# A change to a kernel

A Trainium2 kernel in raw Bass. Each change is traced through the code before it is run; then its result is given, and at the end why.

## The inputs

From the reference program:

~~~python
kernel_name = 'mk_xattn_ffn_d1_seqx_r2_837a37'
~~~

The reference program's inputs, by name, type and shape:

~~~text
x: float32 [4, 1024, 1024]
ctx_1024: float32 [4, 1024, 512]
L0_xattn_in_proj_w: float32 [1024, 512]
L0_xattn_conv_w: float32 [1024, 4]
L0_xattn_conv_b: float32 [1024]
L0_xattn_x_proj_w: float32 [64, 1024]
L0_xattn_dt_proj_w: float32 [1024, 32]
L0_xattn_dt_proj_b: float32 [1024]
L0_xattn_A_log: float32 [1024, 16]
L0_xattn_D: float32 [1024]
L0_ffn_switch_w: float32 [8, 1048576]
L0_ffn_switch_b: float32 [8]
L0_ffn_w1: float32 [8, 64, 64]
L0_ffn_b1: float32 [8, 64]
L0_ffn_w2: float32 [8, 64, 64]
L0_ffn_b2: float32 [8, 64]
L0_ffn_w3: float32 [1024, 1024]
L0_ffn_b3: float32 [1024]
~~~

## The kernel

This version passes the check below. Parts that the changes do not touch are left out, as marked.

~~~python
from contextlib import ExitStack
import concourse.bass as bass
from concourse import mybir
F32 = mybir.dt.float32
U32 = mybir.dt.uint32
ALU = mybir.AluOpType
ACT = mybir.ActivationFunctionType
AX = mybir.AxisListType
P = 128
NB, L, DI, DM = 4, 1024, 1024, 512
T = 512
TH = L // T
TB = T // P
J = DI // P
N = 16
DR = 32
DC = 4
E = 8
HD = 64
DK = DM // P
EPS = 1e-5
# ... lines 22 to 24 left out
SWL = DI // SD
QD = 512
NQ = DI // QD
RA = 4
RH = 3
SLOTS = PAIRS
STEPS = TH * J
ALL = NB * STEPS
AHEAD = 10
UR = 10
PE_PAIRS = range(1, 6)
# ... lines 36 to 41 stand in the diff
def on_pe(g, n):
    return g < STEPS and n // 2 in PE_PAIRS
def product_bank(g, n):
    return (F1, M0, M1)[(N * g + n) % 3] if g < STEPS else (M0, M1)[n % 2]
class Schedule:
    def __init__(self):
        self.slots = [[[] for _ in range(STEPS * SLOTS if b < NB else TAIL)] for b in range(NB + 1)]
        rows = []
        for b in range(NB):
            self.scan(b, rows)
        for b in range(1, NB):
            self.forward(b, rows)
        for b in range(NB):
# ... lines 55 to 67 stand in the diff
                for what, *args in slot:
                    for name, bank in self.banks(b, what, args):
                        self.use[(b, *name)] = (bank, uses[bank])
                        uses[bank] += 1
    def add(self, b, t, *what):
        self.slots[b][t].append(what)
    def scan(self, b, rows):
        for st in range(STEPS):
            t, g = SLOTS * st, STEPS * b + st
            if st % J == J - 1 and 0 < g < ALL - AHEAD + 1:
                self.add(b, t, "in_proj", st - 1)
            if g + 1 < ALL:
# ... lines 80 to 218 left out
def build(nc, x, ctxT, w_inT, conv_w, conv_b, x_projT, dt_projT, dt_b, A_log, D, sw, sw_b,
# ... lines 220 to 222 left out
    with ExitStack() as ctx:
# ... lines 224 to 226 left out
        def sem(name, start=0):
            s = ctx.enter_context(nc.semaphore(name))
            counts.append((s, 1 + start))
            return s
# ... lines 231 to 235 left out
        xpw = sb("xpw", [P, J, DR + 2 * N])
        dtw = sb("dtw", [P, DI])
        cw = sb("cw", [P, J, DC])
        cb = sb("cb", [P, J])
        Dv = sb("Dv", [P, J])
        Av = sb("Av", [P, J * N])
        b1c = sb("b1c", [P, E])
        b2c = sb("b2c", [P, E])
        b3c = sb("b3c", [P, J])
        swb = sb("swb", [P, E])
        ctxs = sb("ctxs", [P, DK, T])
        win = sb("win", [P, 2, DK, P])
# ... lines 248 to 253 left out
        Bb = sb("Bb", [P, N, T])
        Cb = sb("Cb", [P, N, T])
# ... lines 256 to 265 left out
        mv1 = sb("mv1", [P, J, 2])
# ... lines 267 to 269 left out
        bst = sb("bst", [P, 2, 6])
# ... lines 271 to 279 left out
        w1s = sb("w1s", [P, 2, HD])
        w2s = sb("w2s", [P, HD])
        b1s = sb("b1s", [P, 1])
        b2s = sb("b2s", [P, 1])
        xT = sb("xT", [P, J, T])
        hs = sb("hs", [P, 2, T])
        w3h = sb("w3h", [P, J, QD])
        res = sb("res", [P, 2, QD])
        bcs = dtw[P - 2 * N:P, 0:T]
        w12 = hs[:].rearrange("p i (e f) -> p i e f", e=E)
# ... lines 290 to 295 stand in the diff
        tail_rows = [ctxs[:].rearrange("p (r k) t -> p r (k t)", r=2)[:, i] for i in range(2)] \
            + [Bb[:, 0:8, :].rearrange("p (r n) t -> p r (n t)", r=4)[:, i] for i in range(4)]
        hs_tail = sww[:, 1].rearrange("p e d -> p (e d)").rearrange("p (i t) -> p i t", i=2)
        w3_tail = Cb[:, 0:J, :]
        xT_tail = u[:, UR - J:UR, :]
        wt = sww[:, 0].rearrange("p e s -> p (e s)")[:, 0:E * HD].rearrange("p (e f) -> p e f", e=E)
# ... lines 302 to 308 stand in the diff
        bc_loaded = [sem(f"bc_loaded{q}") for q in range(PAIRS)]
        xz_loaded = sem("xz_loaded")
        xt_loaded = sem("xt_loaded")
# ... lines 312 to 325 left out
        a_ready = sem("a_ready")
        evac = [sem(f"evac{s}") for s in range(8)]
        xin_done = sem("xin_done", start=1)
# ... lines 329 to 333 left out
        conv_step = sem("conv_step")
        u_done = sem("u_done")
# ... lines 336 to 340 left out
        du_done = sem("du_done")
# ... lines 342 to 347 left out
        duB_done = sem("duB_done")
# ... lines 349 to 357 left out
        ln1_step = sem("ln1_step")
        ln1_rs = sem("ln1_rs")
        ln1_done = sem("ln1_done")
        row_free = [sem(f"row_free{p}") for p in (0, 1)]
# ... lines 362 to 371 left out
        sel_step = sem("sel_step")
        renorm_done = sem("renorm_done")
        tr_done = sem("tr_done")
# ... lines 375 to 381 stand in the diff
        nc.all_engine_barrier()
        block = ctx.enter_context(nc.Block())
        def turns(slot):
# ... lines 385 to 389 left out
        def count(b, *name):
            return PLAN.use[(b, *name)][1]
        def last_step(b, st, what):
            return count(b, what, st - 1) + 1 if st else count(b - 1, what, STEPS - 1) + 1
# ... lines 394 to 445 left out
        def _(sync):
            e = sync
            def load_row(p, src):
                e.dma_start(row[:, p, :], src.rearrange("o p d -> p (o d)")).then_inc(row_loaded[p], 16)
            def load_win(G, j):
                e.dma_start(win[:, G % 2], w_inT[j]) \
                    .then_inc(win_loaded[G % 2], 16)
            def load_ctx(b, th):
                e.dma_start(ctxs[:], ctxT[b:b + 1, :, th * T:(th + 1) * T]
                            .rearrange("o (k p) t -> p (o k) t", p=P)).then_inc(ctx_loaded, 16)
            def load_bc(c, q):
                for i, dst in ((N, Cb),) if on_pe(J * c, 2 * q) else ((0, Bb), (N, Cb)):
                    e.dma_start(dst[:, 2 * q:2 * q + 2, :], bc_d[c:c + 1, i + 2 * q:i + 2 * q + 2, :]
                                .rearrange("o n t -> (o n) t").partition_broadcast(P)).then_inc(bc_loaded[q], 16)
            def load_xz(b, th, j):
# ... lines 461 to 505 stand in the diff
                    e.wait_ge(row_free[i % 2], 1 + ln1_fills(i - 2))
                if what == "logits":
                    e.wait_ge(sw_used, 1 + sw_index(b, k, SWL - 1) + 1)
                    if k >= TB:
                        e.wait_ge(tr_done, 1 + 2 * turn_index(b, 0, k - TB) + 2)
                if what == "turn":
                    e.wait_ge(tr_done, 1 + 2 * turn_index(b, 1, k) + 2)
            def load_x1(dst, done, b, k):
                e.wait_ge(x1_stored, 1 + 16 * (STEPS * (b + 1) if k >= TB else STEPS * b + J))
                e.dma_start(dst, x1_d[b:b + 1, k * P:(k + 1) * P, :].rearrange("o p d -> p (o d)")).then_inc(done, 16)
# ... lines 516 to 522 left out
            def slot(b, t):
# ... lines 524 to 530 left out
                if b < NB:
                    th, j = divmod(st, J)
                    if q == 5 and g + AHEAD + 1 < ALL:
                        e.wait_ge(xin_done, 1 + g + AHEAD + 1)
                        load_win(g + AHEAD + 1, (g + AHEAD + 1) % J)
                    more = c + 1 < NB * TH
                    if q == 0 and j == J - 1 and more:
                        e.wait_ge(evac[S], 1 + count(b, "x_proj", th) + 1)
# ... lines 539 to 543 left out
                    if q == 6:
                        e.wait_ge(x1_stored, 1 + 16 * g)
                        e.dma_start(xt[:], x[b:b + 1, th * T:(th + 1) * T, j * P:(j + 1) * P]
                                    .rearrange("o (k p) e -> p (o k) e", p=P)).then_inc(xt_loaded, 16)
                    if q == 7 and g + 1 < ALL:
                        e.wait_ge(zT_done, 1 + g + 1)
                        load_xz(*chunk_block(g + 1))
                    if q == 7 and j == J - 3 and b + 1 < NB:
                        e.wait_ge(xin_done, 1 + g + AHEAD + 2)
                        load_ctx(b + 1, th)
# ... lines 554 to 560 stand in the diff
                        else:
                            load_x1(row[:, i % 2, :], row_loaded[i % 2], logit_batch(b, k) if a[0] == "logits" else b - 1, k)
                    elif what == "tail_row":
                        k = a[0]
                        if k >= 2:
                            e.wait_ge(duB_done, 1 + vec_index(ALL - 1, 2 * (k - 1)))
                        load_x1(tail_rows[k], tail_row_loaded[k], NB - 1, TB + 2 + k if k < 2 else k - 2)
                    elif what == "sw_load":
                        k, i = a
                        m = SWL * (k % TB) + i
                        ring = RING_B if k < TB else RING_A if b < NB else RING_T
                        if m >= ring:
                            e.wait_ge(sw_used, 1 + sw_index(b, k, i) - ring + 1)
# ... lines 574 to 582 left out
                        elif m < RING_B + 4 + PAIRS:
                            e.wait_ge(prod_done, 1 + 1 + PAIRS * (ALL - 1) + m - RING_B - 4 + 1)
                        else:
                            n = N // 2 + 2 * (m - RING_B - 4 - PAIRS + 1)
                            e.wait_ge(duB_done, 1 + vec_index(ALL - 1, n))
                        dst, done, _ = sw_tile(b, k, i)
                        e.dma_start(dst, sw[k * P:(k + 1) * P, i]).then_inc(done, 16)
# ... lines 590 to 598 left out
                    elif what == "w3_load":
# ... lines 600 to 604 left out
                        dst, done, _ = w3_of(b, uu, dh, c)
# ... lines 606 to 614 left out
                    elif what == "tile_out":
# ... lines 616 to 618 left out
                        e.wait_ge(evac[bank_of(b, "tile", uu, dh, k)], 1 + count(b, "tile", uu, dh, k) + 1)
# ... lines 620 to 625 left out
        def _(pool):
# ... lines 627 to 630 left out
                            pattern=[[-1, P]], channel_multiplier=1).then_inc(ident_step, 1)
            e.wait_ge(masks, 1 + MASKS)
            def ln1_rstd(b):
# ... lines 634 to 640 stand in the diff
                e.tensor_copy(cw9[:, :, i, i:HL], cw[:, :, 0:HL - i]).then_inc(edge_step, 1)
            e.wait_ge(edge_step, 1 + 1 + HL)
            def edges(b):
# ... lines 644 to 646 left out
                e.tensor_tensor(edge9[:], cw9[:], halo[:].unsqueeze(2).broadcast_to([P, J, HL, HL]), ALU.mult) \
# ... lines 648 to 653 left out
                e.tensor_tensor(edge[:], edge[:], cb[:].unsqueeze(2).broadcast_to([P, J, HL]), ALU.add) \
                    .then_inc(edge_done, 1)
            def du_of(g, delta_ready):
                e.wait_ge(evac[S], delta_ready)
                e.wait_ge(du_done, 1 + g)
                e.wait_ge(du_turned, 1 + min(g, STEPS))
                e.tensor_tensor(du_s[:], delta[:, g % 2, :], u[:, g % UR, :], ALU.mult).then_inc(du_s_done, 1)
# ... lines 661 to 667 stand in the diff
                if late(b, t, 3):
                    e.wait_ge(xt_loaded, 1 + 16 * g)
                    e.wait_ge(yg_done, 1 + g)
                    e.tensor_tensor(xt[:], szT[:], xt[:], ALU.add).then_inc(x1_done, 1)
                if b < NB:
                    th, j = divmod(st, J)
                    s = 2 * (q % RH)
                    e.wait_ge(h_done, 1 + N * g + 2 * q + 2)
                    if th == 0:
                        e.tensor_copy(state[:, j * N + 2 * q:j * N + 2 * q + 2], h[:, s:s + 2, T - 1]) \
# ... lines 678 to 682 left out
                    e.tensor_tensor(h[:, s:s + 2, :], h[:, s:s + 2, :], Cb[:, 2 * q:2 * q + 2, :],
                                    ALU.mult).then_inc(prod_done, 1)
# ... lines 685 to 688 left out
                for what, *a in PLAN.slots[b][t]:
                    if what == "rstd":
# ... lines 691 to 698 left out
                        e.tensor_tensor(nm2[:, p, k:k + 1], mv[:, 2:3], r2[:, p, k:k + 1], ALU.mult).then_inc(nm_done, 1)
# ... lines 700 to 703 left out
        def _(pe):
            e = pe
            def in_proj(loads, par, bank, wait):
                e.wait_ge(win_loaded[par], 1 + 16 * loads)
                e.wait_ge(evac[bank], 1 + wait)
                for k in range(DK):
                    mm = e.matmul(dense[:, bank, :], win[:, par, k, :], ctxs[:, k, :],
                                  start=(k == 0), stop=(k == DK - 1))
                mm.then_inc(xin_done, 1)
            def x_proj(c, th, wait):
                e.wait_ge(u_done, 1 + J * (c + 1))
                e.wait_ge(evac[S], 1 + wait)
                x_proj_part(c, range(J // 2))
            def x_proj_part(c, blocks):
                for k in blocks:
                    mm = e.matmul(dense[0:DR + 2 * N, S, :], xpw[:, k, :], u[:, (J * c + k) % UR, :],
                                  start=(k == 0), stop=(k == J - 1))
                    if k == J - 1:
                        mm.then_inc(xdbl_done, 1)
            def before_softplus(c, j, wait):
                e.wait_ge(dtrows_done, 1 + c + 1)
                e.wait_ge(evac[S], 1 + wait)
                e.matmul(dense[:, S, :], dtw[0:DR + 1, j * P:(j + 1) * P], dtaug[:], start=True, stop=True) \
                    .then_inc(v_done, 1)
            def turn_du(g):
                e.wait_ge(du_s_done, 1 + g + 1)
                e.wait_ge(duT_done, 1 + g)
                for k in range(TB):
                    mm = e.transpose(dense[:, F0, k * P:(k + 1) * P], du_s[:, k * P:(k + 1) * P], ident[:])
                mm.then_inc(du_turned, 1)
            def turn_b(c, rows_copied):
                e.wait_ge(evac[S], 1 + rows_copied)
                for k in range(TB):
                    mm = e.transpose(dense[:, F2, k * N:(k + 1) * N], bcs[0:N, k * P:(k + 1) * P],
                                     ident[P - 2 * N:P - N, P - 2 * N:P - N])
                mm.then_inc(b_turned, 1)
            def times_b(g, n):
# ... lines 741 to 743 left out
                if N * g + n >= 3:
                    e.wait_ge(h_done, 1 + bank_free(g, n))
                for k in range(TB):
                    mm = e.matmul(dense[:, product_bank(g, n), k * P:(k + 1) * P], duT[:, g % 2, k, :],
                                  Bb[:, n, k * P:(k + 1) * P], start=True, stop=True)
                mm.then_inc(duB_pe_done, 1)
            def sum_pair(g, q):
                e.wait_ge(prod_done, 1 + 1 + PAIRS * g + q + 1)
                for i in (0, 1):
                    for k in range(TB):
                        mm = e.matmul(yT[:, k, :], h[:, 2 * (q % RH) + i, k * P:(k + 1) * P], ident[:],
# ... lines 755 to 774 stand in the diff
                g, c = STEPS * b + st, TH * b + st // J
                th, j = divmod(st, J)
                if b == 0:
                    if q == 1 and j == J - 1 and g + 1 < STEPS:
                        turn_b(c + 1, count(b, "x_proj", th) + 1)
# ... lines 780 to 782 left out
                for what, *a in PLAN.slots[b][t]:
                    name = (what, *a)
                    if what == "logit_sum":
                        e.wait_ge(lgr_done, 1 + 2 * b)
                        e.wait_ge(evac[F0], 1 + count(b, *name))
                        for k in (0, 1):
                            mm = e.matmul(dense[:, F0, 0:E], ones[:], lgr[:, k, :], start=(k == 0), stop=(k == 1))
                        mm.then_inc(lg_done, 1)
                    elif what == "turn":
                        uu, k, i = a
                        bank = bank_of(b, *name)
                        if uu == 0:
                            e.wait_ge(norm_done, 1 + f_index(b - 1, TB + k) + 1)
                            rows = row_of(b, "logits", TB + k)[0]
                        else:
                            e.wait_ge(renorm_done, 1 + TB * (b - 1) + k + 1)
                            rows = row_of(b, "turn", k)[0]
                        e.wait_ge(evac[bank], 1 + count(b, *name))
                        for n in range(J // 2):
                            d = (J // 2) * i + n
                            mm = e.transpose(dense[:, bank, n * P:(n + 1) * P], rows[:, d * P:(d + 1) * P], ident[:])
                        mm.then_inc(tr_done, 1)
                    elif what == "hidden":
                        uu, hp = a
                        if hp == 0:
                            e.wait_ge(sel_step, 1 + 9 * b)
                            for i in (0, 1):
                                last = ("turn", uu, TB - 1, i)
                                e.wait_ge(evac[bank_of(b, *last)], 1 + count(b, *last) + 1)
                        for i in (0, 1):
                            bank = bank_of(b, *name, i)
                            e.wait_ge(evac[bank], 1 + count(b, *name, i))
                            e.matmul(dense[:, bank, :], w1s[HD * i:HD * i + HD].rearrange("p k f -> p (k f)"),
                                     xT_of(b, uu)[HD * i:HD * i + HD, hp, :], start=True, stop=True).then_inc(hid_done, 1)
                    elif what == "expert_out":
                        uu, hp = a
                        bank = bank_of(b, *name)
                        for i in (0, 1):
                            made = ("hidden", uu, hp, i)
                            e.wait_ge(evac[bank_of(b, *made)], 1 + count(b, *made) + 1)
                        e.wait_ge(evac[bank], 1 + count(b, *name))
                        for i in (0, 1):
                            mm = e.matmul(dense[HD * i:HD * i + HD, bank, :], w2s[:], hs_of(b, hp)[:, i, :],
                                          start=True, stop=True)
                        mm.then_inc(o_done, 1)
                    elif what == "in_proj":
# ... lines 829 to 835 stand in the diff
                        x_proj_part(c + 1, range(J // 2, J))
                    elif what == "zT":
                        e.wait_ge(zn_done, 1 + g + 1)
                        e.wait_ge(evac[S], 1 + count(b, *name))
                        for k in range(TB):
                            mm = e.transpose(dense[:, S, k * P:(k + 1) * P], xz[:, k * P:(k + 1) * P], ident[:])
                        mm.then_inc(zT_done, 1)
                    elif what == "v":
                        bo, th2, j2 = chunk_block(g + 1)
                        before_softplus(TH * bo + th2, j2, count(b, *name))
                if b == 0 and 2 * q + 4 < N and on_pe(g, 2 * q + 4):
# ... lines 847 to 861 left out
                for what, *a in PLAN.slots[b][t]:
                    if what == "logit":
# ... lines 864 to 868 left out
                        if first:
                            e.wait_ge(evac[F2], 1 + count(b, "logits", k // TB))
                        weights, loaded, value = sw_tile(b, k, i)
                        e.wait_ge(loaded, value)
                        rows = row_of(b, "logits", k)[0]
                        for n in range(SD // 32):
                            lo = i * SD + 32 * n
                            mm = e.matmul(dense[32 * n:32 * n + 32, F2, 0:32 * E], rows[:, lo:lo + 32],
                                          weights[:, :, 32 * n:32 * n + 32],
                                          start=first, stop=(k % TB == TB - 1 and i == SWL - 1))
                        mm.then_inc(sw_used, 1)
                    elif what == "tile":
                        uu, dh, k, part = a
                        bank = bank_of(b, "tile", uu, dh, k)
                        w3, loaded, value = w3_of(b, uu, dh, part)
                        if part == 0:
                            if dh == 0 and k == 0:
                                last = ("expert_out", uu, J - 1)
                                e.wait_ge(evac[bank_of(b, *last)], 1 + count(b, *last) + 1)
                            e.wait_ge(evac[bank], 1 + count(b, "tile", uu, dh, k))
                            for n in range(QD // P):
                                column = QD // P * dh + n
                                e.matmul(dense[:, bank, n * P:(n + 1) * P], b3c[:, column:column + 1].broadcast_to([P, P]),
                                         ident[:], is_transpose=True, start=(n == 0), stop=False, skip_group_check=True)
                        e.wait_ge(loaded, value)
                        for d in range(J // W3C * part, J // W3C * (part + 1)):
                            mm = e.matmul(dense[:, bank, :], xT_of(b, uu)[:, d, k * P:(k + 1) * P], w3[:, d, :],
                                          start=False, stop=(d == J - 1), skip_group_check=True)
                        mm.then_inc(part_done, 1)
            turns(slot)
# ... lines 899 to 909 stand in the diff
                    e.activation(u[:, G % UR, :], dense[:, bank, :], ACT.Identity, scale=cw[:, j, HL:DC],
                                 bias=cb[:, j:j + 1]).then_inc(first_tap, 1)
                else:
                    if j == 0:
                        e.wait_ge(edge_done, 1 + batch + 1)
                    for i in range(HL):
                        a = e.activation(u[:, G % UR, i:i + 1], dense[:, bank, i:i + 1], ACT.Identity,
                                         scale=cw[:, j, HL:DC], bias=edge[:, j, i:i + 1])
                    a.then_inc(col_done, 1)
                    e.activation(u[:, G % UR, HL:T], dense[:, bank, HL:T], ACT.Identity, scale=cw[:, j, HL:DC],
                                 bias=cb[:, j:j + 1]).then_inc(first_tap, 1)
            def silu_u(G, bank, evacs):
                e.wait_ge(evac[bank], 1 + evacs)
                e.activation(u[:, G % UR, :], u[:, G % UR, :], ACT.Silu).then_inc(u_done, 1)
            def split_rows(c):
                e.wait_ge(xdbl_done, 1 + c + 1)
                e.wait_ge(bc_stored, 1 + 16 * c)
                e.copy(dtaug[0:DR], dense[0:DR, S, :]).then_inc(dtrows_done, 1)
                e.copy(bcs, dense[DR:DR + 2 * N, S, :]).then_inc(evac[S], 1)
            def softplus_a(g, p):
                e.wait_ge(v_done, 1 + g + 1)
                e.activation(delta[:, p, :], dense[:, S, :], ACT.Abs).then_inc(sp_step, 1)
                e.wait_ge(sp_step, 1 + 3 * g + 1)
                e.activation(delta[:, p, :], delta[:, p, :], ACT.Exp, scale=-1.0).then_inc(sp_step, 1)
# ... lines 934 to 940 left out
            def copy_duT(g):
                e.wait_ge(du_turned, 1 + g + 1)
                if g >= 2:
                    e.wait_ge(duB_pe_done, 1 + pe_index(g - 1, 0))
                e.copy(duT[:, g % 2].rearrange("p k e -> p (k e)"), dense[:, F0, :]).then_inc(duT_done, 1)
# ... lines 946 to 960 stand in the diff
            def slot(b, t):
                st, q = divmod(t, SLOTS)
                g, c = STEPS * b + st, TH * b + st // J
                G = g - 1 + AHEAD
                if b < NB and late(b, t, 0) and st % J == J - 1 and c + 1 < NB * TH:
                    split_rows(c + 1)
                if b < NB and late(b, t, conv_slot(st)) and G < ALL:
                    e.wait_ge(du_s_done, 1 + g)
                    tap_one(G, S, *chunk_block(G))
                if b < NB:
                    th, j = divmod(st, J)
# ... lines 972 to 978 stand in the diff
                            e.wait_ge(h_done, 1 + i - RA + 1)
                        e.activation(dA[:, i % RA, :], delta[:, st % 2, :], ACT.Exp,
                                     scale=Av[:, j * N + n:j * N + n + 1]).then_inc(dA_done, 1)
# ... lines 982 to 987 left out
                    if q == SLOTS - 1 and g + 1 < ALL:
# ... lines 989 to 991 left out
                    if q == 4 and g + 1 < ALL:
                        e.wait_ge(du_s_done, 1 + g)
                        softplus_a(g + 1, (st + 1) % 2)
# ... lines 995 to 1001 stand in the diff
                            .then_inc(evac[S], 1)
                        exp_ln_table()
                for what, *a in PLAN.slots[b][t]:
                    if what == "norm":
                        k = a[0]
                        lb = logit_batch(b, k)
                        rows = row_of(b, "logits", k)[0]
                        e.wait_ge(nm_done, 1 + f_index(lb, k) + 1)
                        e.activation(rows, rows, ACT.Identity, scale=r2[:, lb % 2, k:k + 1],
                                     bias=nm2[:, lb % 2, k:k + 1]).then_inc(norm_done, 1)
                    elif what == "pexp":
# ... lines 1013 to 1015 left out
                    elif what == "renorm":
                        k = a[0]
                        rows, loaded, value = row_of(b, "turn", k)
# ... lines 1019 to 1021 left out
                    elif what == "turned":
                        uu, k, i = a
                        bank = bank_of(b, "turn", *a)
# ... lines 1025 to 1029 left out
                        e.copy(xT_of(b, uu)[:, (J // 2) * i:(J // 2) * (i + 1), k * P:(k + 1) * P],
                               dense[:, bank, :].rearrange("p (d t) -> p d t", t=P)).then_inc(evac[bank], 1)
                    elif what == "gelu":
# ... lines 1033 to 1037 left out
                        for i in (0, 1):
                            bank = bank_of(b, "hidden", uu, hp, i)
                            e.wait_ge(hid_done, 1 + 2 * n + i + 1)
                            e.activation(hs_of(b, hp)[:, i, :], dense[:, bank, :], ACT.Gelu, bias=b1s[:]) \
                                .then_inc(evac[bank], 1)
# ... lines 1043 to 1046 left out
        def _(dve):
# ... lines 1048 to 1050 left out
            e.memset(dtaug[DR:DR + 1], 1.0).then_inc(masks, 1)
            for i in range(E):
                e.memset(iota[:, i:i + 1], float(i)).then_inc(set_up, 1)
            e.wait_ge(ident_step, 3)
            e.wait_ge(set_up, 1 + E)
            e.tensor_copy(diag[:], ident[:, 0:32]).then_inc(set_up, 1)
# ... lines 1057 to 1064 stand in the diff
                s = HL - k
                i = e.scalar_tensor_tensor(out=u[:, G % UR, s:T], in0=dense[:, bank, 0:T - s], scalar=cw[:, j, k:k + 1],
                                           in1=u[:, G % UR, s:T], op0=ALU.mult, op1=ALU.add)
                if k:
                    i.then_inc(conv_step, 1)
                else:
                    i.then_inc(evac[bank], 1)
            def ln1_stats(b, k, fill):
                p = fill % 2
                n = 3 * J * b + 3 * k
                e.wait_ge(row_loaded[p], 1 + 16 * (fill // 2 + 1))
                e.bn_stats(bst[:, 0, :], row[:, p, 0:T]).then_inc(ln1_step, 1)
                e.bn_stats(bst[:, 1, :], row[:, p, T:DI]).then_inc(row_free[p], 1)
                e.wait_ge(ln1_step, 1 + n + 1)
                e.wait_ge(row_free[p], 1 + ln1_fills(fill))
                e.bn_aggr(mv1[:, k, :], bst[:].rearrange("p a b -> p (a b)")).then_inc(ln1_step, 1)
                e.wait_ge(ln1_step, 1 + n + 2)
                e.tensor_scalar(mv1[:, k, 1:2], mv1[:, k, 1:2], EPS, None, ALU.add).then_inc(ln1_step, 1)
                e.wait_ge(ln1_step, 1 + n + 3)
            def ln1_shift(b):
                e.wait_ge(ln1_rs, 1 + b + 1)
                e.scalar_tensor_tensor(out=nm1[:], in0=mv1[:, :, 0], scalar=-1.0, in1=r1[:], op0=ALU.mult,
                                       op1=ALU.mult).then_inc(ln1_done, 1)
                e.wait_ge(ln1_done, 1 + b + 1)
            def softplus_c(g, p, waits):
                e.wait_ge(sp_step, 1 + 3 * g + 3)
# ... lines 1091 to 1104 stand in the diff
                    e.wait_ge(duB_pe_done, 1 + pe_index(J * c - 1, n + 1))
                e.tensor_tensor(Bb[:, n, :].rearrange("p (k t) -> p k t", k=TB), ident[:].unsqueeze(1).broadcast_to([P, TB, P]),
                                dense[:, F2, 0:TB * N].rearrange("p (k n) -> p k n", k=TB)[:, :, n:n + 1]
                                .broadcast_to([P, TB, P]), ALU.mult).then_inc(diag_done, 1)
            for n in range(N):
                if on_pe(0, n):
                    diagonal_b(0, n)
            def slot(b, t):
# ... lines 1113 to 1118 stand in the diff
                    e.tensor_tensor(szT[:], yT[:], szT[:], ALU.mult).then_inc(yg_done, 1)
                for what, *a in PLAN.slots[b][t]:
                    if what == "stats":
                        k = a[0]
                        f = f_index(logit_batch(b, k), k)
                        rows, loaded, value = row_of(b, "logits", k)
                        e.wait_ge(loaded, value)
                        for i in (0, 1):
                            e.bn_stats(bst[:, i, :], rows[:, i * T:(i + 1) * T]).then_inc(mv_step, 1)
                        e.wait_ge(mv_step, 1 + 5 * f + 2)
                        e.wait_ge(nm_done, 1 + f)
                        e.bn_aggr(mv[:, 0:2], bst[:].rearrange("p a b -> p (a b)")).then_inc(mv_step, 1)
                        e.wait_ge(mv_step, 1 + 5 * f + 3)
                        e.tensor_scalar(mv[:, 1:2], mv[:, 1:2], EPS, None, ALU.add).then_inc(mv_step, 1)
                        e.tensor_scalar(mv[:, 2:3], mv[:, 0:1], -1.0, None, ALU.mult).then_inc(mv_step, 1)
                    elif what == "diagonal":
# ... lines 1135 to 1137 left out
                        e.tensor_tensor(lgm[:], dense[:, F2, 0:32 * E].rearrange("p (e i) -> p e i", i=32),
                                        diag[:].unsqueeze(1).broadcast_to([P, E, 32]), ALU.mult) \
                            .then_inc(evac[F2], 1)
                        e.wait_ge(evac[F2], 1 + before + 1)
# ... lines 1142 to 1147 left out
                    elif what == "out_add":
                        uu, hp = a
                        bank = bank_of(b, "expert_out", uu, hp)
                        xo = xT_of(b, uu)
                        e.wait_ge(o_done, 1 + 2 * J * (b - 1) + J * uu + hp + 1)
                        e.scalar_tensor_tensor(out=xo[:, hp, :], in0=dense[:, bank, :], scalar=b2s[:], in1=xo[:, hp, :],
                                               op0=ALU.add, op1=ALU.add).then_inc(evac[bank], 1)
                    elif what == "tile_out":
                        uu, dh, k = a
                        bank = bank_of(b, "tile", uu, dh, k)
# ... lines 1158 to 1160 left out
                        e.tensor_tensor(res[:, n % 2], dense[:, bank, :], res[:, n % 2], ALU.add) \
                            .then_inc(evac[bank], 1)
                    elif what == "ln1_stats":
                        ln1_stats(b + 1, a[0], PLAN.fill[(b, "ln1", a[0])])
                    elif what == "ln1_shift":
                        ln1_shift(b + 1)
                if b == NB:
                    return
                def times_b(g, n):
                    e.wait_ge(du_done, 1 + g + 1)
                    if N * g + n >= 3:
                        e.wait_ge(h_done, 1 + bank_free(g, n))
# ... lines 1173 to 1178 stand in the diff
                conv = late(b, t, conv_slot(st)) and G < ALL
                if conv:
                    e.wait_ge(first_tap, 1 + G + 1)
                    tap(G, 2, jc, S)
                for n in (2 * q, 2 * q + 1):
# ... lines 1184 to 1187 left out
                    e.wait_ge(dA_done, 1 + N * g + n + 1)
# ... lines 1189 to 1213 left out
            def route1(b, before):
                r = 5 * (b - 1)
                e.wait_ge(lg_done, 1 + b)
                e.tensor_tensor(rt[:, 0, :], dense[:, F0, 0:E], swb[:], ALU.add).then_inc(evac[F0], 1)
# ... lines 1218 to 1300 left out
~~~

## The check

Each version is built for the chip and then run in the instruction-level simulator with its race detector on. The run must end, and the outputs must be finite and agree with the reference within bounds. A version can fail by a data race, a semaphore race, a deadlock, NaN or inf, wrong values, a read of memory that it has not written, or a refusal by the build. The simulator fills memory that was never written with NaN and refuses most reads of bytes that still belong to an earlier tile.

## Change 1, to the kernel above

~~~diff
--- before.py
+++ after.py
@@ -36,6 +36,7 @@
 TAIL = 240
 W3C = 4
 RING_A, RING_B, RING_T = 8, 3, 19
+FIRST_S = 2
 S, F0, F1, F2, YT, DU, M0, M1 = 0, 1, 2, 3, 4, 5, 6, 7
 def conv_slot(st):
     return 2 if st % J == J - 1 else 1
@@ -55,13 +56,13 @@
             self.logits(b, rows, list(range(TB)), [80, 83, 95, 103], [83, 91, 99, 109], [8, 8, 8, 12], RING_B)
             self.add(b, 127, "diagonal", 0)
         self.tail(rows)
-        self.ring = [(-1, "ln1", k) for k in range(J)]
+        self.ring = []
         self.fill = {}
         for b, t, *what in sorted(rows, key=lambda r: (r[0], r[1])):
             self.fill[(b, *what)] = len(self.ring)
             self.ring.append((b, *what))
             self.slots[b][t].insert(0, ("row_load", *what))
-        uses = [AHEAD // 2 + 2, AHEAD // 2, 0, 0, 0, 0, 0, 0]
+        uses = [FIRST_S + 1, 2, 2, 1, 1, 1, 1, 1]
         self.use = {}
         for b in range(NB + 1):
             for slot in self.slots[b]:
@@ -290,6 +291,9 @@
         def sw_tiles(a, n):
             flat = a.rearrange("p a b -> p (a b)").rearrange("p (n e d) -> p n e d", n=n, e=E)
             return [flat[:, k] for k in range(n)]
+        first_win = [Bb[:, G, :].rearrange("p (k m) -> p k m", k=DK) for G in range(J)]
+        first_ctx = Bb[:, J:J + DK, :]
+        first_rows = [Cb[:, 2 * k:2 * k + 2, :].rearrange("p r t -> p (r t)") for k in range(J)]
         ring_b = [sww[:, i] for i in range(RING_B)]
         ring_a = [*ring_b, *sw_tiles(hs[:], 1), *sw_tiles(w3h[:], 4)]
         ring_t = [*ring_b, *sw_tiles(w3h[:], 4), *sw_tiles(Cb[:], 8), *sw_tiles(Bb[:, 8:16, :], 4)]
@@ -302,7 +306,12 @@
         dense = ctx.enter_context(nc.psum_tensor("dense", [P, 8, T], F32))
         yT = dense[:, YT, :].rearrange("p (k e) -> p k e", k=TB)
         du = dense[:, DU, :]
+        conv_loaded = sem("conv_loaded")
         const_loaded = sem("const_loaded")
+        first_win_loaded = [sem(f"first_win_loaded{G}") for G in range(J)]
+        first_ctx_loaded = sem("first_ctx_loaded")
+        first_row_loaded = [sem(f"first_row_loaded{k}") for k in range(J)]
+        first_row_read = sem("first_row_read")
         ctx_loaded = sem("ctx_loaded")
         win_loaded = [sem(f"win_loaded{p}") for p in (0, 1)]
         bc_stored = sem("bc_stored")
@@ -375,7 +384,7 @@
         hid_done = sem("hid_done")
         o_done = sem("o_done")
         part_done = sem("part_done")
-        CONSTS = 13
+        CONSTS = 11
         MASKS = 3
         for s_, start in counts:
             nc.sync.sem_inc(s_, start)
@@ -461,45 +470,29 @@
                 e.dma_start(xz[:], x[b:b + 1, j * P:(j + 1) * P, th * T:(th + 1) * T]
                             .rearrange("o e t -> (o e) t")).then_inc(xz_loaded, 16)
             load_ctx(0, 0)
-            load_win(0, 0)
-            load_win(1, 1)
+            e.dma_start(first_win[0], w_inT[0]).then_inc(first_win_loaded[0], 16)
             with nc.allow_non_contiguous_dma(reason="small weights, once"):
-                for dst, src in (
-                    (cw[:], conv_w.rearrange("(j p) k -> p j k", p=P)),
-                    (cb[:], conv_b.rearrange("(j p) -> p j", p=P)),
-                    (xpw[:], x_projT.rearrange("(j p) k -> p j k", p=P)),
-                    (Dv[:], D.rearrange("(j p) -> p j", p=P)),
-                    (Av[:].rearrange("p (j n) -> p j n", n=N), A_log.rearrange("(j p) n -> p j n", p=P)),
-                    (b1c[0:HD], b1.rearrange("e f -> f e")),
-                    (b1c[HD:P], b1.rearrange("e f -> f e")),
-                    (b2c[0:HD], b2.rearrange("e d -> d e")),
-                    (b2c[HD:P], b2.rearrange("e d -> d e")),
-                    (swb[:], sw_b.partition_broadcast(P)),
-                    (b3c[:], b3.rearrange("(j p) -> p j", p=P)),
-                    (dtw[0:DR], dt_projT),
-                    (dtw[DR:DR + 1], dt_b),
-                ):
-                    e.dma_start(dst, src).then_inc(const_loaded, 16)
-            for G in range(2, AHEAD + 1):
-                if G <= J and G >= 1:
-                    k = G - 2
-                    if k >= 2:
-                        e.wait_ge(row_free[k % 2], 1 + k // 2)
-                    load_row(k % 2, x[0:1, k * P:(k + 1) * P, :])
-                e.wait_ge(xin_done, 1 + G)
-                load_win(G, G % J)
-                if G == J:
-                    e.wait_ge(xin_done, 1 + J + 1)
-                    load_ctx(0, 1)
-            e.wait_ge(evac[S], 1 + J // 2 + 1)
+                e.dma_start(cw[:], conv_w.rearrange("(j p) k -> p j k", p=P)).then_inc(conv_loaded, 16)
+                e.dma_start(cb[:], conv_b.rearrange("(j p) -> p j", p=P)).then_inc(conv_loaded, 16)
+            for k in range(J):
+                if k:
+                    e.dma_start(first_win[k], w_inT[k]).then_inc(first_win_loaded[k], 16)
+                e.dma_start(first_rows[k], x[0:1, k * P:(k + 1) * P, :].rearrange("o p d -> p (o d)")) \
+                    .then_inc(first_row_loaded[k], 16)
+            e.dma_start(first_ctx, ctxT[0:1, :, T:L].rearrange("o (k p) t -> p (o k) t", p=P)).then_inc(first_ctx_loaded, 16)
+            load_win(J, 0)
+            load_win(J + 1, 1)
+            load_xz(0, 0, 0)
+            e.wait_ge(xin_done, 1 + J + 1)
+            load_ctx(0, 1)
+            e.wait_ge(evac[S], 1 + FIRST_S)
             e.dma_start(bc_d[0], bcs).then_inc(bc_stored, 16)
             e.wait_ge(bc_stored, 1 + 16)
+            e.wait_ge(xin_done, 1 + 1 + AHEAD)
             for q in range(PAIRS):
+                e.wait_ge(first_row_read, 1 + q + 1)
                 load_bc(0, q)
-            load_xz(0, 0, 0)
-            for k in range(J - 1, J):
-                e.wait_ge(row_free[k % 2], 1 + k // 2)
-                load_row(k % 2, x[0:1, k * P:(k + 1) * P, :])
+            load_win(AHEAD, AHEAD % J)
             def row_unused(i):
                 b, what, k = PLAN.ring[i - 2]
                 if what == "ln1":
@@ -554,7 +547,8 @@
                 for what, *a in PLAN.slots[b][t]:
                     if what == "row_load":
                         i = PLAN.fill[(b, *a)]
-                        row_unused(i)
+                        if i >= 2:
+                            row_unused(i)
                         k = a[1]
                         if a[0] == "ln1":
                             load_row(i % 2, x[b + 1:b + 2, k * P:(k + 1) * P, :])
@@ -634,7 +628,7 @@
                 e.wait_ge(ln1_step, 1 + 3 * J * (b + 1))
                 e.wait_ge(zn_done, 1 + STEPS * b)
                 e.tensor_tensor(r1[:], mv1[:, :, 1], minus_half[:, 0:1].broadcast_to([P, J]), ALU.pow).then_inc(ln1_rs, 1)
-            e.wait_ge(const_loaded, 1 + 16 * CONSTS)
+            e.wait_ge(conv_loaded, 1 + 32)
             e.memset(cw9[:], 0.0).then_inc(edge_step, 1)
             e.wait_ge(edge_step, 1 + 1)
             for i in range(HL):
@@ -661,7 +655,7 @@
                 e.wait_ge(du_s_done, 1 + g + 1)
             edges(0)
             ln1_rstd(0)
-            du_of(0, 1 + AHEAD // 2 + 2)
+            du_of(0, 1 + FIRST_S + 1)
             def slot(b, t):
                 st, q = divmod(t, SLOTS)
                 g, c = STEPS * b + st, TH * b + st // J
@@ -755,20 +749,36 @@
                                       is_transpose=True, start=False, stop=(q == PAIRS - 1 and i == 1),
                                       skip_group_check=True)
                 mm.then_inc(prod_summed, 1)
+            def first_in_proj(G, bank, weights, rows):
+                for k in range(DK):
+                    mm = e.matmul(dense[:, bank, :], weights[:, k, :], rows[:, k, :], start=(k == 0), stop=(k == DK - 1))
+                mm.then_inc(xin_done, 1)
+            def first_x_proj(k):
+                if k == 0:
+                    e.wait_ge(const_loaded, 1 + 16 * CONSTS)
+                    e.wait_ge(evac[S], 1 + 1)
+                e.wait_ge(u_done, 1 + k + 1)
+                x_proj_part(0, (k,))
             e.wait_ge(ctx_loaded, 1 + 16)
             for G in range(J):
-                in_proj(G // 2 + 1, G % 2, G % 2, G // 2)
-            e.wait_ge(const_loaded, 1 + 16 * CONSTS)
+                e.wait_ge(first_win_loaded[G], 1 + 16)
+                first_in_proj(G, G, first_win[G], ctxs)
+                if G >= 2:
+                    first_x_proj(G - 2)
+            first_x_proj(J - 2)
+            e.wait_ge(first_ctx_loaded, 1 + 16)
+            e.wait_ge(win_loaded[0], 1 + 16)
+            e.wait_ge(evac[F0], 1 + 1)
+            first_in_proj(J, F0, win[:, 0], first_ctx)
+            first_x_proj(J - 1)
             e.wait_ge(masks, 1 + MASKS)
             e.wait_ge(ident_step, 3)
-            x_proj(0, 0, J // 2)
-            x_proj_part(0, range(J // 2, J))
-            e.wait_ge(ctx_loaded, 1 + 32)
-            for G in range(J, AHEAD):
-                in_proj(G // 2 + 1, G % 2, G % 2, G // 2 + (1 - G % 2))
-            before_softplus(0, 0, AHEAD // 2 + 1)
-            turn_b(0, AHEAD // 2 + 1)
-            e.wait_ge(evac[F0], 1 + AHEAD // 2)
+            before_softplus(0, 0, FIRST_S)
+            e.wait_ge(win_loaded[1], 1 + 16)
+            e.wait_ge(evac[F1], 1 + 1)
+            first_in_proj(J + 1, F1, win[:, 1], first_ctx)
+            turn_b(0, FIRST_S)
+            e.wait_ge(evac[F0], 1 + 2)
             turn_du(0)
             def slot(b, t):
                 st, q = divmod(t, SLOTS)
@@ -829,7 +839,7 @@
                         G = STEPS * b + a[0] + AHEAD
                         if G % J == 0:
                             e.wait_ge(ctx_loaded, 1 + 16 * (G // J + 1))
-                        in_proj(G // 2 + 1, G % 2, S, count(b, *name))
+                        in_proj((G - J) // 2 + 1, G % 2, S, count(b, *name))
                     elif what == "x_proj":
                         x_proj(c + 1, 1 - th, count(b, *name))
                     elif what == "x_proj_end":
@@ -899,11 +909,25 @@
         @block.scalar
         def _(act):
             e = act
-            e.wait_ge(const_loaded, 1 + 16 * CONSTS)
-            e.activation(Av[:], Av[:], ACT.Exp).then_inc(a_ready, 1)
+            with nc.allow_non_contiguous_dma(reason="small weights, once"):
+                for dst, src in (
+                    (Av[:].rearrange("p (j n) -> p j n", n=N), A_log.rearrange("(j p) n -> p j n", p=P)),
+                    (xpw[:], x_projT.rearrange("(j p) k -> p j k", p=P)),
+                    (dtw[0:DR], dt_projT),
+                    (dtw[DR:DR + 1], dt_b),
+                    (Dv[:], D.rearrange("(j p) -> p j", p=P)),
+                    (b1c[0:HD], b1.rearrange("e f -> f e")),
+                    (b1c[HD:P], b1.rearrange("e f -> f e")),
+                    (b2c[0:HD], b2.rearrange("e d -> d e")),
+                    (b2c[HD:P], b2.rearrange("e d -> d e")),
+                    (b3c[:], b3.rearrange("(j p) -> p j", p=P)),
+                    (swb[:], sw_b.partition_broadcast(P)),
+                ):
+                    e.dma_start(dst, src).then_inc(const_loaded, 16)
+            e.wait_ge(conv_loaded, 1 + 32)
             def tap_one(G, bank, batch, th, j):
                 e.wait_ge(xin_done, 1 + 1 + G + 1)
-                e.wait_ge(u_done, 1 + G)
+                e.wait_ge(u_done, 1 + min(G, J) if G < AHEAD else 1 + G)
                 if th == 0:
                     e.wait_ge(edge_done, 1 + batch)
                     e.copy(halo[:, j, :], dense[:, bank, T - HL:T]).then_inc(halo_done, 1)
@@ -946,15 +970,17 @@
             def exp_ln_table():
                 e.preload_act_table_set("natural_log_exp_and_others")
             for G in range(J):
-                tap_one(G, G % 2, 0, 0, G)
-                silu_u(G, G % 2, G // 2 + 1)
+                tap_one(G, G, 0, 0, G)
+                silu_u(G, G, 1)
+            tap_one(J, F0, 0, 1, 0)
             split_rows(0)
-            for G in range(J, AHEAD):
-                tap_one(G, G % 2, 0, 1, G - J)
-                silu_u(G, G % 2, G // 2 + 1 + (1 - G % 2))
+            exp_ln_table()
+            e.wait_ge(const_loaded, 1 + 16 * CONSTS)
+            e.activation(Av[:], Av[:], ACT.Exp).then_inc(a_ready, 1)
             e.wait_ge(masks, 1 + MASKS)
             softplus_a(0, 0)
             softplus_b(0, 0)
+            tap_one(J + 1, F1, 0, 1, 1)
             copy_du(0)
             copy_duT(0)
             e.wait_ge(a_ready, 3)
@@ -972,7 +998,7 @@
                     if q == 0:
                         e.wait_ge(prod_summed, 1 + PAIRS * g + 1)
                         e.activation(uD[:], u[:, g % UR, :], ACT.Copy, scale=Dv[:, j:j + 1]).then_inc(uD_done, 1)
-                        e.wait_ge(evac[S], 1 + (last_step(b, st, "v") if g else AHEAD // 2 + 2))
+                        e.wait_ge(evac[S], 1 + (last_step(b, st, "v") if g else FIRST_S + 1))
                     for n in (2 * q, 2 * q + 1):
                         i = N * g + n
                         if i >= RA:
@@ -995,7 +1021,10 @@
                         softplus_b(g + 1, (st + 1) % 2)
                     if q == 6:
                         e.wait_ge(x1_done, 1 + g)
-                        if g and G < ALL:
+                        if g == 0:
+                            silu_u(J, F0, 2)
+                            silu_u(J + 1, F1, 2)
+                        elif G < ALL:
                             silu_u(G, S, last_step(b, st, "in_proj"))
                         e.wait_ge(zT_done, 1 + g + 1)
                         e.activation(szT[:].rearrange("p k e -> p (k e)"), dense[:, S, :], ACT.Silu) \
@@ -1057,8 +1086,6 @@
             for i in range(1, 4):
                 e.wait_ge(set_up, 1 + E + i)
                 e.tensor_tensor(diag[:], diag[:], ident[:, 32 * i:32 * i + 32], ALU.add).then_inc(set_up, 1)
-            e.wait_ge(a_ready, 2)
-            e.tensor_scalar(Av[:], Av[:], -1.0, None, ALU.mult).then_inc(a_ready, 1)
             def tap(G, k, j, bank):
                 n = DC - 2 - k
                 e.wait_ge(conv_step, 1 + 2 * G + n)
@@ -1091,14 +1118,28 @@
                 e.scalar_tensor_tensor(out=delta[:, p, :], in0=dense[:, S, :], scalar=0.0, in1=delta[:, p, :],
                                        op0=ALU.max, op1=ALU.add).then_inc(evac[S], 1)
                 e.wait_ge(evac[S], 1 + waits + 1)
-            for G in range(AHEAD):
+            def first_ln1_stats(k):
+                e.wait_ge(first_row_loaded[k], 1 + 16)
+                e.bn_stats(bst[:, 0, :], first_rows[k][:, 0:T]).then_inc(ln1_step, 1)
+                e.bn_stats(bst[:, 1, :], first_rows[k][:, T:DI]).then_inc(first_row_read, 1)
+                e.wait_ge(ln1_step, 1 + 3 * k + 1)
+                e.wait_ge(first_row_read, 1 + k + 1)
+                e.bn_aggr(mv1[:, k, :], bst[:].rearrange("p a b -> p (a b)")).then_inc(ln1_step, 1)
+                e.wait_ge(ln1_step, 1 + 3 * k + 2)
+                e.tensor_scalar(mv1[:, k, 1:2], mv1[:, k, 1:2], EPS, None, ALU.add).then_inc(ln1_step, 1)
+                e.wait_ge(ln1_step, 1 + 3 * k + 3)
+            def first_conv(G, bank):
                 e.wait_ge(first_tap, 1 + G + 1)
                 for k in (2, 1, 0):
-                    tap(G, k, G % J, G % 2)
-                if G >= 2:
-                    ln1_stats(0, G - 2, G - 2)
-            ln1_shift(0)
-            softplus_c(0, 0, AHEAD // 2 + 1)
+                    tap(G, k, G % J, bank)
+            for G in range(J):
+                first_conv(G, G)
+                first_ln1_stats(G)
+            first_conv(J, F0)
+            e.wait_ge(a_ready, 2)
+            e.tensor_scalar(Av[:], Av[:], -1.0, None, ALU.mult).then_inc(a_ready, 1)
+            softplus_c(0, 0, FIRST_S)
+            first_conv(J + 1, F1)
             def diagonal_b(c, n):
                 e.wait_ge(b_turned, 1 + c + 1)
                 if c:
@@ -1113,6 +1154,8 @@
                 st, q = divmod(t, SLOTS)
                 g, c = STEPS * b + st, TH * b + st // J
                 th, j = divmod(st, J)
+                if b == 0 and t == 1:
+                    ln1_shift(0)
                 if late(b, t, 2):
                     e.wait_ge(evac[S], 1 + last_step(b, st, "zT"))
                     e.wait_ge(prod_summed, 1 + PAIRS + PAIRS * g)
@@ -1173,6 +1216,7 @@
                     e.tensor_tensor(dense[:, product_bank(g, n), :], du[:], Bb[:, n, :], ALU.mult).then_inc(duB_done, 1)
                 if g == 0 and q == 0:
                     e.wait_ge(bc_loaded[0], bc_value(0, 0))
+                    e.wait_ge(evac[F1], 1 + 2)
                     for n in (0, 1):
                         times_b(0, n)
                 G, jc = g - 1 + AHEAD, (g - 1 + AHEAD) % J
~~~

### Trace

1. The diff, in order.
- Plan: `FIRST_S = 2`, `ring = []`, and the starting `uses` become 3, 2, 2, 1, 1, 1, 1, 1 for banks 0 to 7.
- Views: `first_win` is Bb rows 0 to 7, `first_ctx` is Bb rows 8 to 11, and `first_rows[k]` is Cb rows 2k and 2k+1.
- Semaphores: `conv_loaded`, `first_win_loaded`, `first_ctx_loaded`, `first_row_loaded` and `first_row_read`; `CONSTS` becomes 11.
- Sync prologue: new loads and new waits; `row_unused` only for `i >= 2`.
- Pool: waits on `conv_loaded`; `du_of(0, 1 + FIRST_S + 1)`.
- PE prologue: eight in_proj into eight banks, x_proj interleaved, then G = 8 into F0 and G = 9 into F1. The in-loop win count becomes `(G - J) // 2 + 1`.
- ACT: issues 11 constant DMAs; the u_done wait is relaxed; silu of 8 and 9 moves to g = 0, q = 6.
- DVE: `first_ln1_stats` and `first_conv`; `ln1_shift(0)` moves to t = 1; a wait on `evac[F1]` is added.

2. Do the evac totals match `uses`? S gets G = 0's last tap, split_rows and softplus_c: 3. F0 gets G = 1 and G = 8: 2. F1 gets G = 2 and G = 9: 2. Banks 3 to 7 get one each. All match. `FIRST_S = 2` is the count after split_rows, which `before_softplus`, `turn_b` and the store of `bcs` wait for.

3. Are the banks free when written? G = 8 into F0 waits `evac[F0], 1 + 1`; G = 9 waits the same on F1; `first_x_proj(0)` waits `evac[S], 1 + 1`. turn_b writes F2 after evac[S] reaches 1+2. That follows xdbl_done, which follows u_done 1+8, and `silu_u(G, G, 1)` waited for every bank's evac. The same chain frees YT, DU, M0 and M1. `turn_du(0)` waits `evac[F0], 1 + 2`. DVE's first product lands in F1 and waits `evac[F1], 1 + 2`. These close.

4. xin_done starts at 2, so block G leaves it at G + 3. ACT's `1 + 1 + G + 1` matches. Sync's `1 + J + 1` = 10 means G = 7 done, the last prologue user of ctxs. Overwriting ctxs by `load_ctx(0, 1)` is therefore safe as a write after read. `1 + 1 + AHEAD` = 12 means G = 9 done, so win[:, 0] and the Bb views are free before load_bc and `load_win(AHEAD, ...)`.

5. Window counts: parity 0 is loaded for G = 8 and then G = 10. In-loop G = 10 waits for (10 − 8)//2 + 1 = 2 loads. G = 11 also waits for 2, the second from sync's q = 5 at g = 0. Middle trip G = 16: 5 loads (8, 10, 12, 14, 16). The count closes.

6. Could load_bc overwrite rows still being read? Pair q writes Cb rows 2q and 2q+1, exactly `first_rows[q]`, after `first_row_read, 1 + q + 1`, raised by the second bn_stats behind the first on VectorE, whose queue is strict FIFO by the Trainium skill's TensorE page. The DVE diagonal writes into Bb wait b_turned, issued behind G = 9 on PE, whose matmuls finish in program order. This closes.

7. Constants: ACT issues 11 DMAs into const_loaded. PE waits for all before x_proj, and ACT waits before Exp on Av. cw and cb are covered by `conv_loaded, 1 + 32`, and DVE gets cw through first_tap. dtw rows 0 to 32 are disjoint from bcs at partitions 96 to 127. This closes.

8. Deadlock on u_done? tap_one for G = 8 and 9 waits 1+8. Silu of 8 and 9 runs at g = 0, q = 6; tap_one(10) at g = 1 waits 1+10. `silu_u(J, F0, 2)` needs evac[F0] 1+2, raised in the DVE prologue. No cycle shows.

9. The removed PE block held `e.wait_ge(ctx_loaded, 1 + 32)` before `for G in range(J, AHEAD)`. Who now waits for `load_ctx(0, 1)`? G = 8 and 9 read first_ctx under `first_ctx_loaded`, which is right for them. G = 10 is the in-loop `in_proj` with a[0] = 0. It reads `ctxs[:, k, :]`, which must hold the th = 1 half. Its guard is `if G % J == 0: e.wait_ge(ctx_loaded, ...)`, and 10 % 8 = 2, so the guard is skipped. G = 11 to 15 skip it too; the next wait is G = 16 with 1+48. PE's only earlier ctx_loaded wait is `1 + 16`, the first half.

10. Does another edge cover it? G = 10 waits `win_loaded[0], 1 + 32`, raised by `load_win(AHEAD, ...)`, which sync issues after load_ctx(0, 1). Between them sync waits evac[S], `bc_stored`, xin_done and first_row_read. bc_stored counts a different DMA, and none of them counts ctx_loaded. The Trainium skill's DMA page says that completion is not FIFO per issuing engine and that only the full semaphore count shows that all data landed. The evac[S] wait comes from compute engines and says nothing of this load. Load three of ctxs, issued at g = 5, cannot help G = 10.

11. Could an omitted line hold the wait? The `in_proj` helper is printed and waits only on win_loaded and evac. Its call site is printed in full. The omitted PE lines are unchanged, and the old kernel had its explicit 1+32 wait in the prologue. Nothing printed orders the DMA write of ctxs with PE's read at G = 10.

12. Row ring: fills 0 and 1 skip `row_unused`, and the row buffer has no prologue user now. ln1_stats for later batches uses n = 24b + 3k, continuing the 24 increments of first_ln1_stats. Closed.

13. Weighing: banks, counts and aliases close, and no cycle was found. What remains is the lost ctx_loaded wait: PE's read of ctxs for G = 10 against the DMA of the second context half. The intervening waits probably leave time for the load to land, so values may well be right, but the access is unordered on every schedule. A detector working on semaphore order should report a data race. The remaining doubt is whether it counts the later DMA of the same queue as ordering.

Verdict before the run: it fails with a data race (chance of passing: 27 in 100).

### Result

The version passed the check.

## Why change 1 passed

A near version failed with a data race:

~~~text
RaceCondition: Single-core race (core 0)
WRITE(dense) without proper synchronization with prior op READ(dense) which is DVE instruction #79, but this WRITE is only synchronized with DVE instructions through #78.
Prior Instruction I-19743 : DVE TensorScalarPtr wait:S[conv_step]>=21 out=[dt.float32@u_set+4611:[[5120, 128], [1, 509]]] in=[dt.float32@dense_set+1024:[[4096, 128], [1, 509]], dt.float32@cw_set+4:[[32, 128], [1, 1]], dt.float32@u_set+4611:[[5120, 128], [1, 509]]] op0=AluOpType.mult reverse0=False op1=AluOpType.add reverse1=False apply_transpose=False is_tensor_scalar_addr=False is_scalar_tensor_tensor=True is_tensor_tensor_scan=False negate_second_output=False  update:S[evac2]++1
[cut]
~~~

From that version to this one:

~~~diff
--- before.py
+++ after.py
@@ -63,5 +63,5 @@
             self.ring.append((b, *what))
             self.slots[b][t].insert(0, ("row_load", *what))
-        uses = [FIRST_S + 1, 2, 2, 1, 0, 0, 0, 0]
+        uses = [FIRST_S + 1, 2, 2, 1, 1, 1, 1, 1]
         self.use = {}
         for b in range(NB + 1):
@@ -1217,4 +1217,5 @@
                 if g == 0 and q == 0:
                     e.wait_ge(bc_loaded[0], bc_value(0, 0))
+                    e.wait_ge(evac[F1], 1 + 2)
                     for n in (0, 1):
                         times_b(0, n)
~~~

DVE's first product is the easiest place to break. `product_bank(0, 0)` is (F1, M0, M1)[0], which is F1, and the prologue's last tap, G = 9, still reads F1. `e.wait_ge(evac[F1], 1 + 2)` holds `times_b(0, 0)` until that tap has raised evac[F1].

The near version lacks this line; its other difference is the starting `uses` of banks 4 to 7, which leaves F1 at 2. Its message gives the prior read: offset 1024 is bank 2, F1; u offset 4611 is 9·512 + 3, so G = 9, tap k = 0, after `conv_step` 21 = 1 + 2·9 + 2. Its update is evac2. The cut message does not name the writer; likely it is `times_b(0, 0)`. If so, the rule is that even a DVE write behind a DVE read of the same bytes needs a wait that covers that read, or an explicit drain.

The removed `ctx_loaded, 1 + 32` wait was survivable. G = 10 waits `win_loaded[0]` at 1 + 32, and its second load was issued by sync after `load_ctx(0, 1)`. The Trainium skill's DMA page says the semaphore write lands after every earlier write of that SDMA engine. Both destinations span 128 partitions, so likely k = 16 for both, and the full count then covers the context. The source shape of `w_inT[j]` is not printed. That the checker uses this ordering is likely, not shown.

On a chip. No chip run of this version is shown, and a pass in the simulator leaves that open.

The trace in hindsight. Step 10 went wrong. It saw that `load_win(AHEAD, AHEAD % J)` follows `load_ctx(0, 1)` on sync, then rejected the edge with "completion is not FIFO per issuing engine". That caution, on the DMA page, is drawn for a later k = 1 DMA against an earlier k = 16 one. The step never worked out k. Both destinations, `ctxs[:]` and `win[:, G % 2]`, have 128 partitions, and the context source is rearranged with p outermost. If `w_inT[j]` also leads with 128, all 16 engines post their strongly ordered increment behind the context data. The parity-0 count is also clean: load 8 was consumed before load 10 was issued.

Step 11's "Nothing printed orders" and step 13's "unordered on every schedule" repeat the error, though step 13 ended by naming the doubt that likely decided it. Step 3 did close the real danger, F1, correctly.

To carry over. When a DMA's own wait is removed, check whether a later DMA from the same issuer, waited for in full, uses every SDMA engine the earlier one used. When a prologue moves into new PSUM banks, check the first main-loop write to each bank, same-engine writes included.
